# Attention middle phase: source of the K rows, the kept copies of Q and K, and the semaphores and setup weights around them

A Trainium2 kernel in raw Bass, reviewed for correctness before it was run.

## The reference

~~~python
import numpy as np
import jax
import jax.numpy as jnp
def _softmax(x, axis=-1):
    return jax.nn.softmax(x, axis=axis)
def _gelu(x):
    return jax.nn.gelu(x, approximate=True)
def _silu(x):
    return jax.nn.silu(x)
def _sigmoid(x):
    return jax.nn.sigmoid(x)
def _layernorm(x, axis=-1, eps=1e-05):
    m = jnp.mean(x, axis=axis, keepdims=True)
    v = jnp.var(x, axis=axis, keepdims=True)
    return (x - m) / jnp.sqrt(v + eps)
def _scatter_add(tgt, idx, src, axis=0):
    return tgt.at[idx].add(src)
def _segment_sum(src, seg, n):
    return jax.ops.segment_sum(src, seg, n)
kernel_name = 'mk_macaron_d1_jaxref_r4_401141'
def setup_inputs(seed: int=0):
    np.random.seed(seed)
    _w = jnp.asarray
    def _L0_attn_setup():
        import jax, jax.numpy as jnp
        import numpy as np
        B, L, D, H = (2, 512, 256, 16)
        d = D // H
        key = jax.random.key(seed)
        ks = jax.random.split(key, 6)
        X = jax.random.normal(ks[0], (B, L, D), dtype=jnp.float32)
        scale = 0.02
        Wq = scale * jax.random.normal(ks[1], (D, D), dtype=jnp.float32)
        Wk = scale * jax.random.normal(ks[2], (D, D), dtype=jnp.float32)
        Wv = scale * jax.random.normal(ks[3], (D, D), dtype=jnp.float32)
        Wc = scale * jax.random.normal(ks[4], (D, D), dtype=jnp.float32)
        Ltri = scale * jax.random.normal(ks[5], (H, d, d), dtype=jnp.float32)
        return {'X': X, 'Wq': Wq, 'Wk': Wk, 'Wv': Wv, 'Wc': Wc, 'Ltri': Ltri}
    _L0_attn_in = _L0_attn_setup()
    def _L0_ffn_setup():
        import math
        import jax, jax.numpy as jnp
        import numpy as np
        TOP_K = 2
        CAP_FACTOR = 1.25
        CLAMP = 10000.0
        key = jax.random.key(seed)
        k1, k2, k3, k4, k5 = jax.random.split(key, 5)
        B, S, D, F, E = (4, 512, 256, 1024, 8)
        std = 0.02
        return {'x': jax.random.normal(k1, (B, S, D), dtype=jnp.float32), 'Wr': jax.random.normal(k2, (D, E), dtype=jnp.float32) * std, 'W1': jax.random.normal(k3, (E, D, F), dtype=jnp.float32) * std, 'W3': jax.random.normal(k4, (E, D, F), dtype=jnp.float32) * std, 'W2': jax.random.normal(k5, (E, F, D), dtype=jnp.float32) * std}
    _L0_ffn_in = _L0_ffn_setup()
    _d = {'L0_attn_X': _L0_attn_in['X'], 'L0_attn_Wq': _L0_attn_in['Wq'], 'L0_attn_Wk': _L0_attn_in['Wk'], 'L0_attn_Wv': _L0_attn_in['Wv'], 'L0_attn_Wc': _L0_attn_in['Wc'], 'L0_attn_Ltri': _L0_attn_in['Ltri'], 'L0_ffn_Wr': _L0_ffn_in['Wr'], 'L0_ffn_W1': _L0_ffn_in['W1'], 'L0_ffn_W3': _L0_ffn_in['W3'], 'L0_ffn_W2': _L0_ffn_in['W2']}
    _x0 = _d['L0_attn_X']
    _d['L0_attn_X'] = jax.random.normal(jax.random.fold_in(jax.random.key(seed), 1), (4, 2048, 256), dtype=_x0.dtype)
    del _x0
    return _d
def reference(L0_attn_X, L0_attn_Wq, L0_attn_Wk, L0_attn_Wv, L0_attn_Wc, L0_attn_Ltri, L0_ffn_Wr, L0_ffn_W1, L0_ffn_W3, L0_ffn_W2):
    def _L0_attn_ref(X, Wq, Wk, Wv, Wc, Ltri):
        import jax, jax.numpy as jnp
        import numpy as np
        B, L, D, H = (2, 512, 256, 16)
        d = D // H
        Bsz, Lq, Dm = X.shape
        Q = (X @ Wq.T).reshape(Bsz, Lq, H, d)
        K = (X @ Wk.T).reshape(Bsz, Lq, H, d)
        V = (X @ Wv.T).reshape(Bsz, Lq, H, d)
        KV = jnp.einsum('blhd,blhe->blhde', K, V)
        KVc = jnp.cumsum(KV, axis=1)
        Y = jnp.einsum('blhd,blhde->blhe', Q, KVc)
        mask = jnp.tril(jnp.ones((1, d, d), dtype=X.dtype))
        Lm = Ltri * mask
        Bm = Lm @ jnp.swapaxes(Lm, -2, -1)
        Y = jnp.einsum('hed,blhd->blhe', Bm, Y)
        Y = Y.reshape(Bsz, Lq, Dm)
        return Y @ Wc.T
    def _L0_ffn_ref(x, Wr, W1, W3, W2):
        import math
        import jax, jax.numpy as jnp
        import numpy as np
        TOP_K = 2
        CAP_FACTOR = 1.25
        CLAMP = 10000.0
        B, S, D = x.shape
        E = Wr.shape[1]
        K = TOP_K
        T = B * S
        cap = max(1, math.ceil(T * K * CAP_FACTOR / E))
        xf = x.reshape(T, D)
        logits = jnp.clip(xf @ Wr, -CLAMP, CLAMP)
        top_v, top_i = jax.lax.top_k(logits, K)
        m = jnp.max(top_v, axis=-1, keepdims=True)
        expv = jnp.exp(top_v - m)
        top_p = expv / (jnp.sum(expv, axis=-1, keepdims=True) + 1e-12)
        Sp = T * K
        experts = top_i.reshape(Sp)
        weights = top_p.reshape(Sp)
        tokens = jnp.repeat(jnp.arange(T), K)
        oh = experts[:, None] == jnp.arange(E)[None, :]
        pos = jnp.sum(jnp.cumsum(oh.astype(jnp.int32), axis=0) * oh, axis=-1) - 1
        kept = pos < cap
        pos_safe = jnp.where(kept, pos, cap)
        xe = jnp.zeros((E, cap + 1, D), x.dtype).at[experts, pos_safe].set(xf[tokens])[:, :cap]
        h = jax.nn.silu(jnp.einsum('ecd,edf->ecf', xe, W1)) * jnp.einsum('ecd,edf->ecf', xe, W3)
        ye = jnp.einsum('ecf,efd->ecd', h, W2)
        yp = ye[experts, jnp.minimum(pos_safe, cap - 1)]
        wk = weights * kept.astype(weights.dtype)
        out = jnp.zeros((T, D), x.dtype).at[tokens].add(wk[:, None] * yp)
        return out.reshape(B, S, D)
    x = L0_attn_X
    x = x + 0.5 * _L0_ffn_ref(_layernorm(x, axis=-1), L0_ffn_Wr, L0_ffn_W1, L0_ffn_W3, L0_ffn_W2)
    x = x + _L0_attn_ref(_layernorm(x, axis=-1), L0_attn_Wq, L0_attn_Wk, L0_attn_Wv, L0_attn_Wc, L0_attn_Ltri)
    x = x + 0.5 * _L0_ffn_ref(_layernorm(x, axis=-1), L0_ffn_Wr, L0_ffn_W1, L0_ffn_W3, L0_ffn_W2)
    return x
_drawn_inputs = setup_inputs
def setup_inputs(seed=0):
    import zlib
    import numpy as np
    out = dict(_drawn_inputs(seed))
    spreads = {}
    factors = {'L0_attn_Wq': 3.036,
     'L0_attn_Wk': 2.973,
     'L0_attn_Wv': 3.026,
     'L0_attn_Wc': 2.998,
     'L0_attn_Ltri': 4.086,
     'L0_ffn_Wr': 12.063,
     'L0_ffn_W1': 3.937,
     'L0_ffn_W3': 3.898,
     'L0_ffn_W2': 3.884}
    for name, (base, spread) in spreads.items():
        noise = np.random.default_rng([zlib.crc32(name.encode()), seed]).standard_normal(out[name].shape)
        drawn = base * np.exp(spread * noise) if base else spread * noise
        out[name] = jnp.asarray(drawn.astype(out[name].dtype))
    for name, factor in factors.items():
        out[name] = (out[name] * factor).astype(out[name].dtype)
    return out
~~~

## The kernel before

This version passed the check below.

Parts that the change does not touch are left out, as marked.

~~~python
from contextlib import ExitStack
import concourse.bass as bass
from concourse import mybir
F32 = mybir.dt.float32
F32R = mybir.dt.float32r
BF16 = mybir.dt.bfloat16
I32 = mybir.dt.int32
U32 = mybir.dt.uint32
ALU = mybir.AluOpType
ACT = mybir.ActivationFunctionType
AX_X = mybir.AxisListType.X
P = 128
T = 4 * 2048
D = 256
KD = D // P
E = 8
TOPK = 2
F = 1024
KF = F // P
CAP = -(-T * TOPK * 5 // (4 * E))
H = 16
HD = D // H
HH = P // HD
NC = 4
GT = NC * P
G = T // GT
GB = 2048 // GT
TS = 256
TPE = CAP // TS
SLOTS = E * CAP
FJ = KF // 2
WCOLS = KD * 2 * F + KF * D
W2AT = KD * 2 * F
PIECES = 12
PIECE = WCOLS // PIECES
NR = 8
GR = T // (NR * P)
ROWS = T + TS
SCOLS = SLOTS // P
EPS = 1e-5
CLAMP = 10000.0
DROPPED = 1.0e6
RSQRT_SEED = float(0x5F3759DF)
VSTEP = P + HD
# ... lines 45 to 48 left out
def wait_alone(eng, sem, value, passed):
    eng.wait_ge(sem, value)
    eng.sem_inc(passed, 1)
def mm3(pe, out, a, b, first, last):
    pe.matmul(out, a[0], b[0], start=first, stop=False)
    pe.matmul(out, a[0], b[1], start=False, stop=False)
    return pe.matmul(out, a[1], b[0], start=False, stop=last)
class Memory:
    def __init__(self, nc, ctx, prefix):
        self.nc, self.ctx, self.prefix = nc, ctx, prefix
    def sb(self, name, shape, dt=F32):
        return self.ctx.enter_context(self.nc.sbuf_tensor(self.prefix + name, shape, dt))
    def ps(self, name):
        return self.ctx.enter_context(self.nc.psum_tensor(self.prefix + name, [P, 512], F32))
    def sem(self, name):
        return self.ctx.enter_context(self.nc.semaphore(self.prefix + name))
# ... lines 65 to 77 left out
class Norm:
# ... lines 79 to 104 left out
    def run(self, dve, src, dst, done):
# ... lines 106 to 108 left out
        for c in range(self.n):
            ins = dve.tensor_scalar(dst[:, c, :], src(c), self.mv[:, c, 0:1], self.rstd[:, c:c + 1],
                                    ALU.subtract, ALU.mult)
        ins.then_inc(done, 1)
class Router:
    def __init__(self, m, k, n, turn_banks, lg_bank, rank_bank, table, bufs, xnT=None, at=0):
        self.k, self.n, self.table = k, n, table
        self.turn_banks, self.lg_bank, self.rank_bank = turn_banks, lg_bank, rank_bank
        self.LG_AT, self.RANK_AT = at, at + n * E
        self.xnT = m.sb("r_xnT", [P, KD, n * P]) if xnT is None else xnT
        self.lg = m.sb("r_lg", [P, n, E])
        self.top = m.sb("r_top", [P, n, 8])
# ... lines 121 to 159 left out
    def transposes(self, pe, g, xn):
        pe.wait_ge(self.xn_ready, g + 1)
        for b in range(self.n // 2):
# ... lines 163 to 165 left out
            for c in range(2):
                for h in range(KD):
                    at = (h * 2 + c) * P
                    ins = pe.transpose(bank[:, at:at + P], xn[:, 2 * b + c, h * P:(h + 1) * P], self.k.ident[:])
            ins.then_inc(self.turned, 1)
    def keep_xnT(self, act, g):
        for b in range(self.n // 2):
            act.wait_ge(self.turned, self.n // 2 * g + b + 1)
            bank = self.turn_banks[b % len(self.turn_banks)]
            act.activation(self.xnT[:, :, b * 2 * P:(b + 1) * 2 * P],
                           bank[:].rearrange("p (h t) -> p h t", h=KD), ACT.Copy).then_inc(self.xnT_ready, 1)
    def logits(self, pe, g):
        pe.wait_ge(self.xnT_ready, self.n // 2 * (g + 1))
# ... lines 179 to 184 left out
    def choose(self, dve, g):
# ... lines 186 to 192 left out
        dve.drain()
        dve.tensor_tensor(self.diff[:], self.top[:, :, 1], self.top[:, :, 0], ALU.subtract).then_inc(self.diff_ready, 1)
        for c in range(n):
            dve.max_index(self.topi[:, c, :], self.top[:, c, :], self.lg[:, c, :])
# ... lines 197 to 237 left out
    def place_rest(self, dve, g, b, entered):
# ... lines 239 to 249 left out
        token = self.k.token[:].rearrange("p (g c) -> p g c", c=n)
        token = token[:, g] if isinstance(g, int) else token[:, bass.ds(g, 1)].rearrange("p o c -> p (o c)")
        dve.tensor_copy(entry[:, :, :, 0].bitcast(I32), token.unsqueeze(2).broadcast_to([P, n, TOPK]))
        dve.tensor_scalar(entry[:, :, :, 1], self.prob[:], 0.5, None, ALU.mult)
# ... lines 254 to 274 left out
        dve.drain()
        dve.tensor_scalar(cnti, cnti, TS.bit_length() - 1, None, ALU.logical_shift_right)
        dve.drain()
        dve.tensor_scalar(cnt, cnti, 1.0, None, ALU.max)
        dve.drain()
        dve.tensor_copy(ntile[:], cnt)
        dve.tensor_tensor_scan(scan, cnt, zero, 0.0, ALU.add, ALU.add)
        dve.memset(first_tile[:, 0:1], 0.0)
        dve.drain()
        dve.tensor_copy(first_tile[:, 1:E + 1], scan)
class Setup:
    def __init__(self, m, k, inputs, bank_b, bank_m):
        self.k, self.inputs, self.pb, self.pm = k, inputs, bank_b, bank_m
        self.raw_qk = m.sb("su_raw_qk", [P, KD, 2 * D])
        self.raw_vk = m.sb("su_raw_vk", [P, KD, 2 * D])
        self.wc = m.sb("su_wc", [P, KD, D])
        self.lt = m.sb("su_lt", [P, KD, HD])
        self.low = m.sb("su_low", [P, P])
        self.lbd = m.sb("su_lbd", [P, KD, P])
        self.bbd = m.sb("su_bbd", [P, KD, P])
        self.wr_loaded, self.loads = m.sem("su_wr_loaded"), m.sem("su_loads")
        self.masks0, self.masks = m.sem("su_masks0"), m.sem("su_masks")
        self.split, self.tri_ready = m.sem("su_split"), m.sem("su_tri_ready")
        self.bbd_made, self.bbd_ready = m.sem("su_bbd_made"), m.sem("su_bbd_ready")
        self.fold_made = m.sem("su_fold_made")
    def load_router(self, q):
        q.dma_start(self.k.wr[:], self.inputs["wr"].rearrange("(k p) n -> p k n", p=P)).then_inc(self.wr_loaded, 16)
    def load(self, q):
        inputs, loads = self.inputs, self.loads
        def by_k(w):
            return w.rearrange("(k p) n -> p k n", p=P)
        q.dma_start(self.raw_qk[:, :, 0:D], by_k(inputs["wqT"])).then_inc(loads, 16)
        q.dma_start(self.raw_qk[:, :, D:2 * D], by_k(inputs["wkT"])).then_inc(loads, 16)
        q.dma_start(self.raw_vk[:, :, 0:D], by_k(inputs["wvT"])).then_inc(loads, 16)
        q.dma_start(self.raw_vk[:, :, D:2 * D], by_k(inputs["wkT"])).then_inc(loads, 16)
        q.dma_start(self.wc[:], by_k(inputs["wcT"])).then_inc(loads, 16)
        q.dma_start(self.lt[:], inputs["ltriT"].rearrange("(a h) k e -> (h k) a e", a=KD)).then_inc(loads, 16)
    def make_masks(self, pool):
        k, masks0 = self.k, self.masks0
        pool.memset(k.ident[:], 0.0)
        pool.memset(k.before[:], 1.0)
        pool.memset(k.causal[:], 1.0)
        pool.memset(k.heads[:], 1.0)
        pool.iota(k.expert_i[:], pattern=[[1, E]], base=0, channel_multiplier=0)
        pool.iota(k.region_i[:], pattern=[[CAP, E]], base=0, channel_multiplier=0)
        pool.iota(k.later_i[:], pattern=[[0, G // GB], [1, GB]], base=0, channel_multiplier=0)
        pool.iota(k.token[:], pattern=[[P, T // P]], base=0, channel_multiplier=1)
        pool.iota(k.spare[:], pattern=[[P, TS // P]], base=T, channel_multiplier=1)
        pool.memset(k.ones[:], 1.0).then_inc(masks0, 1)
        pool.wait_ge(masks0, 1)
        pool.affine_select(out=k.ident[:], in_=k.ident[:], compare_op=ALU.not_equal, fill=1.0,
                           base=0, pattern=[[-1, P]], channel_multiplier=1)
        pool.affine_select(out=k.before[:], in_=k.before[:], compare_op=ALU.is_ge, fill=0.0,
# ... lines 328 to 335 left out
        pool.wait_ge(masks0, 3)
        pool.tensor_copy(k.same_head[:].rearrange("p (h e) -> p h e", e=HD),
                         k.heads[:].unsqueeze(2).broadcast_to([P, HH, HD])).then_inc(self.masks, 1)
    def numbers(self, dve):
        k = self.k
        dve.wait_ge(self.masks0, 1)
        dve.tensor_copy(k.expert[:], k.expert_i[:])
        dve.tensor_copy(k.region[:], k.region_i[:])
        dve.tensor_scalar(k.later[:], k.later_i[:].rearrange("p a b -> p (a b)"), 0.5, None, ALU.is_gt)
    def spread_tri(self, dve):
        k = self.k
        dve.wait_ge(self.masks, 1)
        dve.tensor_tensor(self.low[:], k.causal[:], k.same_head[:], ALU.mult)
        dve.drain()
        dve.wait_ge(self.loads, 16 * 6)
        for a in range(KD):
            dve.tensor_tensor(self.lbd[:, a, :].rearrange("p (h e) -> p h e", e=HD),
                              self.low[:].rearrange("p (h e) -> p h e", e=HD),
                              self.lt[:, a, :].unsqueeze(1).broadcast_to([P, HH, HD]),
                              ALU.mult).then_inc(self.tri_ready, 1)
    def low_parts(self, dve):
        k = self.k
        dve.wait_ge(self.split, 2)
        dve.tensor_tensor(k.wqk[1][:], self.raw_qk[:], k.wqk[0][:].bitcast(F32), ALU.subtract)
        dve.tensor_tensor(k.wvk[1][:], self.raw_vk[:], k.wvk[0][:].bitcast(F32), ALU.subtract)
        dve.wait_ge(self.split, 3)
        dve.tensor_tensor(k.fold[1][:].rearrange("p a n -> p (a n)"), self.pm[:],
                          k.fold[0][:].bitcast(F32).rearrange("p a n -> p (a n)"), ALU.subtract)
    def high_parts(self, act):
        k = self.k
        act.wait_ge(self.loads, 16 * 6)
        act.activation(k.wqk[0][:], self.raw_qk[:], ACT.Copy).then_inc(self.split, 1)
        act.activation(k.wvk[0][:], self.raw_vk[:], ACT.Copy).then_inc(self.split, 1)
        act.wait_ge(self.bbd_made, 1)
        act.activation(self.bbd[:], self.pb[:, 0:KD * P].rearrange("p (a n) -> p a n", a=KD),
                       ACT.Copy).then_inc(self.bbd_ready, 1)
        act.wait_ge(self.fold_made, 1)
        act.activation(k.fold[0][:], self.pm[:].rearrange("p (a n) -> p a n", a=KD), ACT.Copy).then_inc(self.split, 1)
    def fold_heads(self, pe):
        pe.wait_ge(self.tri_ready, KD)
        for a in range(KD):
            ins = pe.matmul(self.pb[:, a * P:(a + 1) * P], self.lbd[:, a, :], self.lbd[:, a, :], start=True, stop=True)
        ins.then_inc(self.bbd_made, 1)
        pe.wait_ge(self.bbd_ready, 1)
        for a in range(KD):
            ins = pe.matmul(self.pm[:, a * D:(a + 1) * D], self.bbd[:, a, :], self.wc[:, a, :], start=True, stop=True)
        ins.then_inc(self.fold_made, 1)
def piece(t, q):
    return t[:, q * PIECE:(q + 1) * PIECE]
def load_expert(sp, w, e, raw, raw_loaded, n):
    w1, w3, w2 = w
    pick = (lambda t: t[e]) if isinstance(e, int) else (lambda t: t[bass.ds(e, 1)].rearrange("o a b -> (o a) b"))
    for q in range(PIECES):
        wait(sp, raw_loaded[q % 2], 16 * (PIECES // 2 * n + q // 2))
        if q * PIECE < W2AT:
            kk, col = divmod(q * PIECE, 2 * F)
            src = pick(w1 if col < F else w3)[kk * P:(kk + 1) * P, col % F:col % F + PIECE]
            dst = piece(raw, q)
        else:
            row = (q * PIECE - W2AT) // D * P
            src = pick(w2)[row:row + PIECE // D * P, :].rearrange("(k p) d -> p k d", p=P)
            dst = piece(raw, q).rearrange("p (k d) -> p k d", d=D)
        sp.dma_start(dst, src).then_inc(raw_loaded[q % 2], 16)
def wait_raw(eng, raw_loaded, n, q=None):
    if q is None:
        for b in range(2):
            eng.wait_ge(raw_loaded[b], 16 * (PIECES // 2) * (n + 1))
    else:
        eng.wait_ge(raw_loaded[q % 2], 16 * (PIECES // 2 * n + q // 2 + 1))
def route_phase(nc, k, attention, x_in, xn_out, x1_out, out, tables, w, slot_a, raw, raw_loaded, tiles_out):
    ntile, first_tile = tiles_out
    with ExitStack() as ctx:
# ... lines 408 to 424 left out
        def group(t, g):
            return t[g] if isinstance(g, int) else t[bass.ds(g, 1)].rearrange("o p c d -> p (o c) d")
        def rounds(eng, step):
            for s in range(2):
# ... lines 429 to 432 left out
        with nc.Block() as block:
# ... lines 434 to 455 left out
            def _(act):
# ... lines 457 to 472 left out
                wait_raw(act, raw_loaded, 0)
                act.activation(slot_a[0][:], raw[:], ACT.Copy).then_inc(w_high, 1)
                act.wait_ge(cleared, 16 * 5)
                for s in range(2):
# ... lines 477 to 479 left out
            def _(dve):
# ... lines 481 to 508 left out
                dve.wait_ge(w_high, 1)
                dve.tensor_tensor(slot_a[1][:], raw[:], slot_a[0][:].bitcast(F32), ALU.subtract).then_inc(w_low, 1)
                r.tiles(dve, ntile, first_tile)
            @block.gpsimd
# ... lines 513 to 535 left out
def expert_phase(nc, k, name, xn, acc, table, w, slot_a, raw, raw_loaded, tiles, loaded):
    ntile, first_tile = tiles
    with ExitStack() as ctx:
# ... lines 539 to 547 left out
        xrow = m.sb("xrow", [P, 2, D])
        xT = [m.sb("xT_hi", [P, KD, TS], F32R), m.sb("xT_lo", [P, KD, TS], F32R)]
        gate = m.sb("gate", [P, 2, 512])
        hid = m.sb("hid", [P, 2, 512])
# ... lines 552 to 556 left out
        psy = m.ctx.enter_context(nc.psum_tensor(name + "psy", [P, 2, 512], F32))
# ... lines 558 to 588 left out
        with nc.Block() as block:
# ... lines 590 to 655 left out
            def _(pe):
                pe.nop().then_inc(x_turned, 1)
                pe.nop().then_inc(y_made, 1)
                def turn(n_loaded):
                    pe.wait_ge(x_loaded, n_loaded)
                    for half in range(KD):
                        for sub in range(2):
                            at = half * TS + sub * P
                            ins = pe.transpose(psx[:, at:at + P], xrow[:, sub, half * P:(half + 1) * P], k.ident[:])
                    ins.then_inc(x_turned, 1)
                def tile(e, s, t, g):
# ... lines 667 to 675 left out
                    for j in range(FJ):
                        pe.wait_ge(hid_ready, 4 * g + j + 1)
                        for fi in range(2):
                            f = 2 * j + fi
                            for ps, base in ((ps1[j % 2], 0), (ps3[j % 2], F)):
                                for kk in range(KD):
                                    ins = mm3(pe, ps[:, fi * TS:(fi + 1) * TS], wt(kk * 2 * F + base + f * P),
                                              (xT[0][:, kk, :], xT[1][:, kk, :]), kk == 0, kk == KD - 1)
                        ins.then_inc(h_made, 1)
                    turn(32 * g + 64)
                    pe.wait_ge(y_kept, g + 1)
                    for j in range(FJ):
                        pe.wait_ge(h_ready, 4 * g + j + 1)
                        for fi in range(2):
                            f = 2 * j + fi
                            for sub in range(2):
                                at = f * TS + sub * P
                                ins = mm3(pe, psy[:, sub, 0:D], (h[0][:, at:at + P], h[1][:, at:at + P]), w2t(f),
                                          f == 0, f == KF - 1)
                    ins.then_inc(y_made, 1)
# ... lines 696 to 700 left out
            def _(act):
                def high_w(e, s, q):
                    wait_raw(act, raw_loaded, e + loaded - 1, q)
                    act.activation(piece(slots[1 - s][0], q), piece(raw, q), ACT.Copy).then_inc(w_high, 1)
                def high_x(n):
                    act.wait_ge(x_turned, n)
                    act.activation(xT[0][:], psx[:].rearrange("p (k t) -> p k t", k=KD), ACT.Copy).then_inc(x_high, 1)
                def tile(e, s, t, g):
                    if first_of(t):
                        act.wait_ge(y_made, g + 1)
                    for j in range(FJ):
# ... lines 712 to 714 left out
                        act.wait_ge(hid_ready, 4 * g + j + 3)
                        act.activation(h[0][:, j * 512:(j + 1) * 512], hid[:, j % 2, :], ACT.Copy).then_inc(h_high, 1)
                        if first_of(t):
                            for q in with_pair[j]:
# ... lines 719 to 725 left out
                    for sub in range(2):
                        ins = act.activation(yrow[:, sub, :], psy[:, sub, 0:D], ACT.Copy, scale=y_weight[:, sub:sub + 1])
                    ins.then_inc(y_kept, 1)
                    if first_of(t):
# ... lines 730 to 734 left out
            def _(dve):
                dve.nop().then_inc(hid_ready, 2)
                dve.nop().then_inc(w_low, PIECES)
                def low_w(e, s, q):
                    dve.wait_ge(w_high, PIECES * e + q + 1)
                    dve.tensor_tensor(piece(slots[1 - s][1], q), piece(raw, q), piece(slots[1 - s][0], q).bitcast(F32),
                                      ALU.subtract).then_inc(w_low, 1)
                def low_x(n):
                    dve.wait_ge(x_high, n)
                    dve.tensor_tensor(xT[1][:], psx[:].rearrange("p (k t) -> p k t", k=KD), xT[0][:].bitcast(F32),
                                      ALU.subtract).then_inc(x_ready, 1)
                def tile(e, s, t, g):
                    for j in range(FJ):
# ... lines 748 to 752 left out
                        dve.tensor_tensor(h[1][:, at], hid[:, j % 2, :], h[0][:, at].bitcast(F32),
                                          ALU.subtract).then_inc(h_ready, 1)
                        if first_of(t):
                            for q in with_pair[j]:
# ... lines 757 to 761 left out
                low_x(1)
                experts(dve, tile)
def middle_phase(nc, k, x1_in, xn_out, x2_out, table, tiles_out):
    ntile, first_tile = tiles_out
    with ExitStack() as ctx:
        m = Memory(nc, ctx, "mi_")
        x1 = m.sb("x1", [P, 2, NC, D])
        shared = m.sb("xn", [P, NC * D])
        xn = shared[:].rearrange("p (c d) -> p c d", c=NC)
        xT = [m.sb("xT_hi", [P, KD, GT], F32R), m.sb("xT_lo", [P, KD, GT], F32R)]
        qT = m.sb("qT", [P, KD, GT])
        qkT = [m.sb("qkT_hi", [P, 2 * KD, GT], F32R), m.sb("qkT_lo", [P, 2 * KD, GT], F32R)]
        qx = [[m.sb(f"qx{b}_{part}", [P, KD, HH, P], F32R) for part in ("hi", "lo")] for b in range(2)]
        vpad = [m.sb(f"vpad{b}", [P, KD * HH * P + P]) for b in range(2)]
        kt = [m.sb(f"kt{b}", [P, D]) for b in range(2)]
        prob = [m.sb(f"prob{b}", [P, H, P]) for b in range(2)]
        state = [m.sb(f"state{b}", [P, KD, P]) for b in range(2)]
        update = m.sb("update", [P, KD, P])
        yT = [m.sb("yT_hi", [P, KD, P], F32R), m.sb("yT_lo", [P, KD, P], F32R)]
        xn2 = m.sb("xn2", [P, NC, D])
        sc = [m.ps("sc0"), m.ps("sc1")]
        wide = [m.ps("wide0"), m.ps("wide1")]
        vk, yt, kv, op = m.ps("vk"), m.ps("yt"), m.ps("kv"), m.ps("op")
        norm1, norm2 = Norm(m, "n1", NC), Norm(m, "n2", NC)
        r = Router(m, k, NC, wide, op, op, table, 2, xnT=shared[:].rearrange("p (h t) -> p h t", h=KD), at=D)
        x_loaded = m.sem("x_loaded")
        norm1_ready = m.sem("norm1_ready")
        xn_ready = m.sem("xn_ready")
        norm2_ready = m.sem("norm2_ready")
        turned = m.sem("turned")
        x_high = m.sem("x_high")
        xT_ready = m.sem("xT_ready")
        qk_made = m.sem("qk_made")
        q_kept = m.sem("q_kept")
        qk_high = m.sem("qk_high")
        qk_low = m.sem("qk_low")
        qx_ready = m.sem("qx_ready")
        vk_made = m.sem("vk_made")
        vk_kept = m.sem("vk_kept")
        sc_made = m.sem("sc_made")
        prob_ready = m.sem("prob_ready")
        kv_made = m.sem("kv_made")
        state_ready = m.sem("state_ready")
        fresh = m.sem("fresh")
        y_made = m.sem("y_made")
        y_high = m.sem("y_high")
        y_ready = m.sem("y_ready")
        o_made = m.sem("o_made")
# ... lines 810 to 814 left out
        def group(t, g):
            return t[g] if isinstance(g, int) else t[bass.ds(g, 1)].rearrange("o p c d -> p (o c) d")
        def rounds(eng, step):
            step(0, 0, True, False)
# ... lines 819 to 824 left out
        with nc.Block() as block:
            @block.sync
            def _(sp):
# ... lines 828 to 835 left out
                def step(g, s, first, last):
                    if not first:
                        store_x2(g - 1, 1 - s)
                    if not last:
                        if first:
                            wait_alone(sp, norm1_ready, 1, k.passed)
                        else:
                            wait_alone(sp, r.xn_ready, g, k.passed)
                            wait_alone(sp, x2_stored, 16 * g, k.passed)
                        load(g + 1, 1 - s)
                    if not first:
                        store_xn2(g - 1)
                load(0, 0)
                rounds(sp, step)
                store_x2(G - 1, 1)
                store_xn2(G - 1)
                sp.wait_ge(x2_stored, 16 * G)
                sp.wait_ge(xn2_stored, 16 * G)
            @block.gpsimd
            def _(pool):
                def set_out(g, c):
                    wait(pool, sc_made, 4 * (NC * g + c - 1))
                    for half in range(KD):
                        pool.wait_ge(qk_high, 2 * KD * g + half + 1)
                        pool.wait_ge(qk_low, 2 * KD * g + half + 1)
                        for part in range(2):
                            ins = pool.tensor_tensor(
                                qx[c % 2][part][:, half],
                                qkT[part][:, half, c * P:(c + 1) * P].bitcast(F32).unsqueeze(1).broadcast_to([P, HH, P]),
                                k.heads[:].unsqueeze(2).broadcast_to([P, HH, P]), ALU.mult)
                        ins.then_inc(qx_ready, 1)
                def step(g, s, first, last):
                    for c in range(1, NC):
                        set_out(g, c)
                    if not (isinstance(g, int) and g < 2):
                        r.enter(pool, g - 2, s)
                    if not last:
                        set_out(g + 1, 0)
# ... lines 874 to 881 left out
            @block.tensor
            def _(pe):
                def turn(g):
                    pe.wait_ge(xn_ready, g + 1)
                    for b in range(2):
                        for c in range(2):
                            for h in range(KD):
                                at = (h * 2 + c) * P
                                ins = pe.transpose(wide[b][:, at:at + P], xn[:, 2 * b + c, h * P:(h + 1) * P], k.ident[:])
                        ins.then_inc(turned, 1)
                def project_qk(g):
                    pe.wait_ge(xT_ready, 2 * g + 2)
                    for n in range(2 * KD):
                        if n >= 2:
                            pe.wait_ge(q_kept, KD * g + n - 1)
                        for kk in range(KD):
                            cols = slice(n * P, (n + 1) * P)
                            ins = mm3(pe, wide[n % 2][:], (k.wqk[0][:, kk, cols], k.wqk[1][:, kk, cols]),
                                      (xT[0][:, kk, :], xT[1][:, kk, :]), kk == 0, kk == KD - 1)
                        ins.then_inc(qk_made, 1)
                def project_vk(g, c):
                    wait(pe, vk_kept, 2 * (NC * g + c))
                    rows = slice(c * P, (c + 1) * P)
                    for kk in range(KD):
                        ins = mm3(pe, vk[:], (xT[0][:, kk, rows], xT[1][:, kk, rows]),
                                  (k.wvk[0][:, kk, :], k.wvk[1][:, kk, :]), kk == 0, kk == KD - 1)
                    ins.then_inc(vk_made, 1)
                def scores(g, c, quarters):
                    for q in quarters:
                        half, u = q // 2, 16 * g + 4 * c + q
                        if c == 0 and q % 2 == 0:
                            pe.wait_ge(qk_high, 2 * KD * g + KD + half + 1)
                            pe.wait_ge(qk_low, 2 * KD * g + KD + half + 1)
                        if q % 2 == 0:
                            pe.wait_ge(qx_ready, KD * (NC * g + c) + half + 1)
                        wait(pe, prob_ready, u - 1)
                        heads = slice((q % 2) * 4, (q % 2) * 4 + 4)
                        mm3(pe, sc[q % 2][:], [t[:, KD + half, c * P:(c + 1) * P] for t in qkT],
                            [t[:, half, heads, :] for t in qx[c % 2]], True, True).then_inc(sc_made, 1)
                def vdiag(c, half):
                    at = half * HH * P
                    return vpad[c % 2][:, at:at + HH * VSTEP].rearrange("p (h x) -> p h x", x=VSTEP)[:, :, 0:HD]
                def update_state(g, c):
                    pe.wait_ge(vk_kept, 2 * (NC * g + c + 1))
                    wait(pe, state_ready, NC * g + c)
                    for half in range(KD):
                        ins = pe.matmul(kv[:, half * P:(half + 1) * P], kt[c % 2][:, half * P:(half + 1) * P],
                                        vdiag(c, half), start=True, stop=True)
                    ins.then_inc(kv_made, 1)
                def attend_state(g, c):
                    wait(pe, state_ready, NC * g + c)
                    if c == 0:
                        pe.wait_ge(fresh, g + 1)
                    wait(pe, y_ready, NC * g + c)
                    for half in range(KD):
                        pe.matmul(yt[:, half * P:(half + 1) * P], state[c % 2][:, half, :],
                                  qT[:, half, c * P:(c + 1) * P], start=(half == 0), stop=False)
                def attend_chunk(g, c):
                    for half in range(KD):
                        out = yt[:, half * P:(half + 1) * P]
                        for hh in range(HH):
# ... lines 943 to 948 left out
                def project_out(g, c):
                    pe.wait_ge(y_ready, NC * g + c + 1)
                    wait(pe, x2_ready, NC * g + c)
                    for half in range(KD):
                        ins = mm3(pe, op[:, 0:D], (yT[0][:, half, :], yT[1][:, half, :]),
                                  (k.fold[0][:, half, :], k.fold[1][:, half, :]), half == 0, half == KD - 1)
                    ins.then_inc(o_made, 1)
                def step(g, s, first, last):
                    project_vk(g, 0)
                    scores(g, 0, (0, 1))
                    if not first:
                        project_out(g - 1, 3)
                    scores(g, 0, (2, 3))
                    for c in range(NC):
                        update_state(g, c)
                        if not first and c >= 2:
                            pe.wait_ge(x2_ready, NC * g + c)
                            if c == 2:
                                r.logits(pe, g - 1)
                            else:
                                r.ranks(pe, g - 1)
                        if c == 0:
                            pe.wait_ge(q_kept, KD * (g + 1))
                        attend_state(g, c)
                        if not last and c == 3:
                            project_qk(g + 1)
                        attend_chunk(g, c)
                        if not first and c == 1:
                            pe.wait_ge(qk_low, 2 * KD * (g + 1))
                            r.transposes(pe, g - 1, xn2)
                        if c < NC - 1:
                            project_vk(g, c + 1)
                            scores(g, c + 1, (0, 1))
                            if not last and c == 2:
                                turn(g + 1)
                            if not first and c == 2:
                                pe.wait_ge(r.chosen_ready, g)
                            project_out(g, c)
                            scores(g, c + 1, (2, 3))
                    if not first:
                        pe.wait_ge(r.rank_read, g)
                turn(0)
                project_qk(0)
# ... lines 992 to 996 left out
                r.ranks(pe, G - 1)
                r.count(pe, G)
            @block.scalar
            def _(act):
                def keep_vk(g, c):
                    act.wait_ge(vk_made, NC * g + c + 1)
                    wait(act, y_made, KD * (NC * g + c - 1))
                    dst = vpad[c % 2]
                    for half in range(KD):
                        at = half * HH * P
                        ins = act.activation(
                            dst[:, at:at + HH * VSTEP].rearrange("p (h x) -> p h x", x=VSTEP)[:, :, 0:HD],
                            vk[:, half * P:(half + 1) * P].rearrange("p (h e) -> p h e", e=HD), ACT.Copy)
                    ins.then_inc(vk_kept, 1)
                    act.activation(kt[c % 2][:], vk[:, D:2 * D], ACT.Copy).then_inc(vk_kept, 1)
                def high_x(g):
                    for b in range(2):
                        act.wait_ge(turned, 2 * g + b + 1)
                        act.activation(xT[0][:, :, b * 2 * P:(b + 1) * 2 * P],
                                       wide[b][:].rearrange("p (h t) -> p h t", h=KD), ACT.Copy).then_inc(x_high, 1)
                def high_qk(g):
                    for n in range(2 * KD):
                        act.wait_ge(qk_made, 2 * KD * g + n + 1)
                        if n < KD:
                            act.activation(qT[:, n, :], wide[n % 2][:], ACT.Copy).then_inc(q_kept, 1)
                            act.wait_ge(q_kept, KD * g + n + 1)
                            act.activation(qkT[0][:, n, :], qT[:, n, :], ACT.Copy).then_inc(qk_high, 1)
                        else:
                            act.activation(qkT[0][:, n, :], wide[n % 2][:], ACT.Copy).then_inc(qk_high, 1)
                def norm_x1(g, s):
                    act.wait_ge(norm1_ready, g + 1)
                    norm1.scaled(act, lambda c: x1[:, s, c, :], xn, xn_ready)
                def norm_x2(g, s):
                    act.wait_ge(norm2_ready, g + 1)
                    wait(act, xn2_stored, 16 * g)
                    norm2.scaled(act, lambda c: x1[:, s, c, :], xn2, r.xn_ready)
                def step(g, s, first, last):
                    keep_vk(g, 0)
                    for c in range(NC):
                        if not last and c == 2:
                            wait(act, r.lg_made, g)
                            norm_x1(g + 1, 1 - s)
                        if not last and c == 3:
# ... lines 1040 to 1042 left out
                        act.activation(yT[0][:], yt[:, 0:KD * P].rearrange("p (a t) -> p a t", a=KD),
                                       ACT.Copy).then_inc(y_high, 1)
                        if not first and c == 1:
                            r.keep_xnT(act, g - 1)
# ... lines 1047 to 1063 left out
            def _(dve):
# ... lines 1065 to 1071 left out
                def advance(g, c):
                    dve.wait_ge(kv_made, NC * g + c + 1)
                    dve.tensor_tensor(update[:], kv[:, 0:KD * P].rearrange("p (a t) -> p a t", a=KD),
                                      k.same_head[:].unsqueeze(1).broadcast_to([P, KD, P]), ALU.mult)
                    dve.drain()
                    wait(dve, y_made, KD * (NC * g + c))
                    dve.tensor_tensor(state[(c + 1) % 2][:], state[c % 2][:], update[:], ALU.add).then_inc(state_ready, 1)
                def low_y(g, c):
                    dve.wait_ge(y_high, NC * g + c + 1)
                    dve.tensor_tensor(yT[1][:], yt[:, 0:KD * P].rearrange("p (a t) -> p a t", a=KD),
                                      yT[0][:].bitcast(F32), ALU.subtract).then_inc(y_ready, 1)
                def add_out(g, s, c):
                    dve.wait_ge(o_made, NC * g + c + 1)
                    dve.tensor_tensor(x1[:, s, c, :], op[:, 0:D], x1[:, s, c, :], ALU.add).then_inc(x2_ready, 1)
                def low_x(g):
                    for b in range(2):
                        dve.wait_ge(x_high, 2 * g + b + 1)
                        cols = slice(b * 2 * P, (b + 1) * 2 * P)
                        dve.tensor_tensor(xT[1][:, :, cols], wide[b][:].rearrange("p (h t) -> p h t", h=KD),
                                          xT[0][:, :, cols].bitcast(F32), ALU.subtract).then_inc(xT_ready, 1)
                def low_qk(g, parts):
                    for n in parts:
                        dve.wait_ge(qk_high, 2 * KD * g + n + 1)
                        dve.tensor_tensor(qkT[1][:, n, :], qT[:, n, :] if n < KD else wide[n % 2][:], qkT[0][:, n, :].bitcast(F32),
                                          ALU.subtract).then_inc(qk_low, 1)
                def moments_x1(g, s):
                    dve.wait_ge(x_loaded, 16 * g + 16)
                    wait(dve, xn_ready, g)
                    for c in range(NC):
                        norm1.statistics(dve, x1[:, s, c, :], c)
                    norm1.moments(dve, norm1_ready)
                def stats_x2(g, s, c):
                    dve.wait_ge(x2_ready, NC * g + c + 1)
                    if c == NC - 1:
                        wait(dve, r.xn_ready, g)
                    norm2.statistics(dve, x1[:, s, c, :], c)
                def step(g, s, first, last, i):
                    at = slice(g, g + 1) if isinstance(g, int) else bass.ds(g, 1)
                    wait(dve, state_ready, NC * g)
                    dve.tensor_scalar(state[0][:], state[0][:], k.later[:, at], None, ALU.mult).then_inc(fresh, 1)
# ... lines 1112 to 1160 left out
class Constants:
    def __init__(self, m, wr_dram):
        self.wr_dram = wr_dram
        self.ident = m.sb("ident", [P, P])
        self.before = m.sb("before", [P, P], BF16)
        self.ones = m.sb("ones", [P, P], BF16)
        self.causal = m.sb("causal", [P, P])
        self.heads = m.sb("heads", [P, HH])
        self.same_head = m.sb("same_head", [P, P])
        self.expert_i = m.sb("expert_i", [P, E], I32)
        self.region_i = m.sb("region_i", [P, E], I32)
        self.later_i = m.sb("later_i", [P, G // GB, GB], I32)
        self.token = m.sb("token", [P, T // P], I32)
        self.spare = m.sb("spare", [P, TS // P], I32)
        self.expert = m.sb("expert", [P, E])
        self.region = m.sb("region", [P, E])
        self.later = m.sb("later", [P, G])
        self.passed = m.sem("passed")
        self.wr = m.sb("wr", [P, KD, E])
        self.wqk = [m.sb(f"wqk{i}", [P, KD, 2 * D], F32R) for i in range(2)]
        self.wvk = [m.sb(f"wvk{i}", [P, KD, 2 * D], F32R) for i in range(2)]
        self.fold = [m.sb(f"fold{i}", [P, KD, D], F32R) for i in range(2)]
def macaron(nc, x, wqT, wkT, wvT, wcT, ltriT, wr, w1, w3, w2, out):
    xn = nc.dram_tensor("normed_rows", (ROWS, D), F32).ap()
    x1 = nc.dram_tensor("x1", (ROWS, D), F32).ap()
    tables = [nc.dram_tensor(f"table{i}", (SLOTS, 2), F32).ap() for i in range(2)]
    weights = (w1, w3, w2)
    with ExitStack() as ctx:
        m = Memory(nc, ctx, "c_")
        k = Constants(m, wr)
        slot_a = [m.sb("wa_hi", [P, WCOLS], F32R), m.sb("wa_lo", [P, WCOLS], F32R)]
        raw_loaded = [m.sem(f"raw_loaded{b}") for b in range(2)]
        tiles = [(m.sb(f"ntile{i}", [P, E], I32), m.sb(f"first{i}", [P, E + 1], I32)) for i in range(2)]
        attention = dict(wqT=wqT, wkT=wkT, wvT=wvT, wcT=wcT, ltriT=ltriT, wr=wr)
        with ExitStack() as early:
            raw = early.enter_context(nc.sbuf_tensor("raw1", [P, WCOLS], F32))
# ... lines 1197 to 1199 left out
        with ExitStack() as late:
            raw = late.enter_context(nc.sbuf_tensor("raw2", [P, WCOLS], F32))
            expert_phase(nc, k, "e2_", xn, out, tables[1], weights, slot_a, raw, raw_loaded, tiles[1], 2 + E)
def kernel(L0_attn_X, L0_attn_Wq, L0_attn_Wk, L0_attn_Wv, L0_attn_Wc, L0_attn_Ltri,
# ... lines 1204 to 1208 left out
    arrays = {
        "x": np.asarray(L0_attn_X).reshape(T, D),
        "wqT": np.asarray(L0_attn_Wq).T, "wkT": np.asarray(L0_attn_Wk).T,
        "wvT": np.asarray(L0_attn_Wv).T, "wcT": np.asarray(L0_attn_Wc).T,
        "ltriT": np.asarray(L0_attn_Ltri).transpose(0, 2, 1),
        "wr": np.asarray(L0_ffn_Wr), "w1": np.asarray(L0_ffn_W1),
# ... lines 1215 to 1218 left out
    args = [nc.dram_tensor(n, a.shape, mybir.dt.from_np(a.dtype), kind="ExternalInput").ap()
            for n, a in arrays.items()]
    out = nc.dram_tensor("out", (ROWS, D), F32, kind="ExternalOutput").ap()
# ... lines 1222 to 1225 left out
~~~

## The change

The middle phase projected K twice: once transposed for the scores and once as rows beside V for the state update. This version projects K once. It keeps the transposed result in full precision in `kT`, and makes the row form with two TensorE transposes per chunk into the second half of the `vk` bank. The joint V and K weight pair shrinks to V alone, one setup load goes away, and Q and K share one keep-then-split path counted by `qk_kept`. Waits that the new path already covers are removed.

~~~diff
--- before.py
+++ after.py
@@ -285,9 +285,9 @@
 class Setup:
     def __init__(self, m, k, inputs, bank_b, bank_m):
         self.k, self.inputs, self.pb, self.pm = k, inputs, bank_b, bank_m
         self.raw_qk = m.sb("su_raw_qk", [P, KD, 2 * D])
-        self.raw_vk = m.sb("su_raw_vk", [P, KD, 2 * D])
+        self.raw_v = m.sb("su_raw_v", [P, KD, D])
         self.wc = m.sb("su_wc", [P, KD, D])
         self.lt = m.sb("su_lt", [P, KD, HD])
         self.low = m.sb("su_low", [P, P])
         self.lbd = m.sb("su_lbd", [P, KD, P])
@@ -304,10 +304,9 @@
         def by_k(w):
             return w.rearrange("(k p) n -> p k n", p=P)
         q.dma_start(self.raw_qk[:, :, 0:D], by_k(inputs["wqT"])).then_inc(loads, 16)
         q.dma_start(self.raw_qk[:, :, D:2 * D], by_k(inputs["wkT"])).then_inc(loads, 16)
-        q.dma_start(self.raw_vk[:, :, 0:D], by_k(inputs["wvT"])).then_inc(loads, 16)
-        q.dma_start(self.raw_vk[:, :, D:2 * D], by_k(inputs["wkT"])).then_inc(loads, 16)
+        q.dma_start(self.raw_v[:], by_k(inputs["wvT"])).then_inc(loads, 16)
         q.dma_start(self.wc[:], by_k(inputs["wcT"])).then_inc(loads, 16)
         q.dma_start(self.lt[:], inputs["ltriT"].rearrange("(a h) k e -> (h k) a e", a=KD)).then_inc(loads, 16)
     def make_masks(self, pool):
         k, masks0 = self.k, self.masks0
@@ -346,9 +345,9 @@
         k = self.k
         dve.wait_ge(self.masks, 1)
         dve.tensor_tensor(self.low[:], k.causal[:], k.same_head[:], ALU.mult)
         dve.drain()
-        dve.wait_ge(self.loads, 16 * 6)
+        dve.wait_ge(self.loads, 16 * 5)
         for a in range(KD):
             dve.tensor_tensor(self.lbd[:, a, :].rearrange("p (h e) -> p h e", e=HD),
                               self.low[:].rearrange("p (h e) -> p h e", e=HD),
                               self.lt[:, a, :].unsqueeze(1).broadcast_to([P, HH, HD]),
@@ -356,17 +355,17 @@
     def low_parts(self, dve):
         k = self.k
         dve.wait_ge(self.split, 2)
         dve.tensor_tensor(k.wqk[1][:], self.raw_qk[:], k.wqk[0][:].bitcast(F32), ALU.subtract)
-        dve.tensor_tensor(k.wvk[1][:], self.raw_vk[:], k.wvk[0][:].bitcast(F32), ALU.subtract)
+        dve.tensor_tensor(k.wv[1][:], self.raw_v[:], k.wv[0][:].bitcast(F32), ALU.subtract)
         dve.wait_ge(self.split, 3)
         dve.tensor_tensor(k.fold[1][:].rearrange("p a n -> p (a n)"), self.pm[:],
                           k.fold[0][:].bitcast(F32).rearrange("p a n -> p (a n)"), ALU.subtract)
     def high_parts(self, act):
         k = self.k
-        act.wait_ge(self.loads, 16 * 6)
+        act.wait_ge(self.loads, 16 * 5)
         act.activation(k.wqk[0][:], self.raw_qk[:], ACT.Copy).then_inc(self.split, 1)
-        act.activation(k.wvk[0][:], self.raw_vk[:], ACT.Copy).then_inc(self.split, 1)
+        act.activation(k.wv[0][:], self.raw_v[:], ACT.Copy).then_inc(self.split, 1)
         act.wait_ge(self.bbd_made, 1)
         act.activation(self.bbd[:], self.pb[:, 0:KD * P].rearrange("p (a n) -> p a n", a=KD),
                        ACT.Copy).then_inc(self.bbd_ready, 1)
         act.wait_ge(self.fold_made, 1)
@@ -772,9 +771,10 @@
         qT = m.sb("qT", [P, KD, GT])
         qkT = [m.sb("qkT_hi", [P, 2 * KD, GT], F32R), m.sb("qkT_lo", [P, 2 * KD, GT], F32R)]
         qx = [[m.sb(f"qx{b}_{part}", [P, KD, HH, P], F32R) for part in ("hi", "lo")] for b in range(2)]
         vpad = [m.sb(f"vpad{b}", [P, KD * HH * P + P]) for b in range(2)]
-        kt = [m.sb(f"kt{b}", [P, D]) for b in range(2)]
+        kT = m.sb("kT", [P, KD, GT])
+        krow = [m.sb(f"krow{b}", [P, D]) for b in range(2)]
         prob = [m.sb(f"prob{b}", [P, H, P]) for b in range(2)]
         state = [m.sb(f"state{b}", [P, KD, P]) for b in range(2)]
         update = m.sb("update", [P, KD, P])
         yT = [m.sb("yT_hi", [P, KD, P], F32R), m.sb("yT_lo", [P, KD, P], F32R)]
@@ -791,9 +791,9 @@
         turned = m.sem("turned")
         x_high = m.sem("x_high")
         xT_ready = m.sem("xT_ready")
         qk_made = m.sem("qk_made")
-        q_kept = m.sem("q_kept")
+        qk_kept = m.sem("qk_kept")
         qk_high = m.sem("qk_high")
         qk_low = m.sem("qk_low")
         qx_ready = m.sem("qx_ready")
         vk_made = m.sem("vk_made")
@@ -855,9 +855,8 @@
             def _(pool):
                 def set_out(g, c):
                     wait(pool, sc_made, 4 * (NC * g + c - 1))
                     for half in range(KD):
-                        pool.wait_ge(qk_high, 2 * KD * g + half + 1)
                         pool.wait_ge(qk_low, 2 * KD * g + half + 1)
                         for part in range(2):
                             ins = pool.tensor_tensor(
                                 qx[c % 2][part][:, half],
@@ -892,9 +891,9 @@
                 def project_qk(g):
                     pe.wait_ge(xT_ready, 2 * g + 2)
                     for n in range(2 * KD):
                         if n >= 2:
-                            pe.wait_ge(q_kept, KD * g + n - 1)
+                            pe.wait_ge(qk_kept, 2 * KD * g + n - 1)
                         for kk in range(KD):
                             cols = slice(n * P, (n + 1) * P)
                             ins = mm3(pe, wide[n % 2][:], (k.wqk[0][:, kk, cols], k.wqk[1][:, kk, cols]),
                                       (xT[0][:, kk, :], xT[1][:, kk, :]), kk == 0, kk == KD - 1)
@@ -902,16 +901,19 @@
                 def project_vk(g, c):
                     wait(pe, vk_kept, 2 * (NC * g + c))
                     rows = slice(c * P, (c + 1) * P)
                     for kk in range(KD):
-                        ins = mm3(pe, vk[:], (xT[0][:, kk, rows], xT[1][:, kk, rows]),
-                                  (k.wvk[0][:, kk, :], k.wvk[1][:, kk, :]), kk == 0, kk == KD - 1)
+                        mm3(pe, vk[:, 0:D], (xT[0][:, kk, rows], xT[1][:, kk, rows]),
+                            (k.wv[0][:, kk, :], k.wv[1][:, kk, :]), kk == 0, kk == KD - 1)
+                    if c == 0:
+                        pe.wait_ge(qk_kept, 2 * KD * (g + 1))
+                    for half in range(KD):
+                        ins = pe.transpose(vk[:, D + half * P:D + (half + 1) * P], kT[:, half, rows], k.ident[:])
                     ins.then_inc(vk_made, 1)
                 def scores(g, c, quarters):
                     for q in quarters:
                         half, u = q // 2, 16 * g + 4 * c + q
                         if c == 0 and q % 2 == 0:
-                            pe.wait_ge(qk_high, 2 * KD * g + KD + half + 1)
                             pe.wait_ge(qk_low, 2 * KD * g + KD + half + 1)
                         if q % 2 == 0:
                             pe.wait_ge(qx_ready, KD * (NC * g + c) + half + 1)
                         wait(pe, prob_ready, u - 1)
@@ -924,9 +926,9 @@
                 def update_state(g, c):
                     pe.wait_ge(vk_kept, 2 * (NC * g + c + 1))
                     wait(pe, state_ready, NC * g + c)
                     for half in range(KD):
-                        ins = pe.matmul(kv[:, half * P:(half + 1) * P], kt[c % 2][:, half * P:(half + 1) * P],
+                        ins = pe.matmul(kv[:, half * P:(half + 1) * P], krow[c % 2][:, half * P:(half + 1) * P],
                                         vdiag(c, half), start=True, stop=True)
                     ins.then_inc(kv_made, 1)
                 def attend_state(g, c):
                     wait(pe, state_ready, NC * g + c)
@@ -966,16 +968,13 @@
                             if c == 2:
                                 r.logits(pe, g - 1)
                             else:
                                 r.ranks(pe, g - 1)
-                        if c == 0:
-                            pe.wait_ge(q_kept, KD * (g + 1))
                         attend_state(g, c)
                         if not last and c == 3:
                             project_qk(g + 1)
                         attend_chunk(g, c)
                         if not first and c == 1:
-                            pe.wait_ge(qk_low, 2 * KD * (g + 1))
                             r.transposes(pe, g - 1, xn2)
                         if c < NC - 1:
                             project_vk(g, c + 1)
                             scores(g, c + 1, (0, 1))
@@ -1007,23 +1006,21 @@
                         ins = act.activation(
                             dst[:, at:at + HH * VSTEP].rearrange("p (h x) -> p h x", x=VSTEP)[:, :, 0:HD],
                             vk[:, half * P:(half + 1) * P].rearrange("p (h e) -> p h e", e=HD), ACT.Copy)
                     ins.then_inc(vk_kept, 1)
-                    act.activation(kt[c % 2][:], vk[:, D:2 * D], ACT.Copy).then_inc(vk_kept, 1)
+                    act.activation(krow[c % 2][:], vk[:, D:2 * D], ACT.Copy).then_inc(vk_kept, 1)
                 def high_x(g):
                     for b in range(2):
                         act.wait_ge(turned, 2 * g + b + 1)
                         act.activation(xT[0][:, :, b * 2 * P:(b + 1) * 2 * P],
                                        wide[b][:].rearrange("p (h t) -> p h t", h=KD), ACT.Copy).then_inc(x_high, 1)
                 def high_qk(g):
                     for n in range(2 * KD):
                         act.wait_ge(qk_made, 2 * KD * g + n + 1)
-                        if n < KD:
-                            act.activation(qT[:, n, :], wide[n % 2][:], ACT.Copy).then_inc(q_kept, 1)
-                            act.wait_ge(q_kept, KD * g + n + 1)
-                            act.activation(qkT[0][:, n, :], qT[:, n, :], ACT.Copy).then_inc(qk_high, 1)
-                        else:
-                            act.activation(qkT[0][:, n, :], wide[n % 2][:], ACT.Copy).then_inc(qk_high, 1)
+                        whole = (qT, kT)[n // KD][:, n % KD, :]
+                        act.activation(whole, wide[n % 2][:], ACT.Copy).then_inc(qk_kept, 1)
+                        act.wait_ge(qk_kept, 2 * KD * g + n + 1)
+                        act.activation(qkT[0][:, n, :], whole, ACT.Copy).then_inc(qk_high, 1)
                 def norm_x1(g, s):
                     act.wait_ge(norm1_ready, g + 1)
                     norm1.scaled(act, lambda c: x1[:, s, c, :], xn, xn_ready)
                 def norm_x2(g, s):
@@ -1091,9 +1088,9 @@
                                           xT[0][:, :, cols].bitcast(F32), ALU.subtract).then_inc(xT_ready, 1)
                 def low_qk(g, parts):
                     for n in parts:
                         dve.wait_ge(qk_high, 2 * KD * g + n + 1)
-                        dve.tensor_tensor(qkT[1][:, n, :], qT[:, n, :] if n < KD else wide[n % 2][:], qkT[0][:, n, :].bitcast(F32),
+                        dve.tensor_tensor(qkT[1][:, n, :], (qT, kT)[n // KD][:, n % KD, :], qkT[0][:, n, :].bitcast(F32),
                                           ALU.subtract).then_inc(qk_low, 1)
                 def moments_x1(g, s):
                     dve.wait_ge(x_loaded, 16 * g + 16)
                     wait(dve, xn_ready, g)
@@ -1177,9 +1174,9 @@
         self.later = m.sb("later", [P, G])
         self.passed = m.sem("passed")
         self.wr = m.sb("wr", [P, KD, E])
         self.wqk = [m.sb(f"wqk{i}", [P, KD, 2 * D], F32R) for i in range(2)]
-        self.wvk = [m.sb(f"wvk{i}", [P, KD, 2 * D], F32R) for i in range(2)]
+        self.wv = [m.sb(f"wv{i}", [P, KD, D], F32R) for i in range(2)]
         self.fold = [m.sb(f"fold{i}", [P, KD, D], F32R) for i in range(2)]
 def macaron(nc, x, wqT, wkT, wvT, wcT, ltriT, wr, w1, w3, w2, out):
     xn = nc.dram_tensor("normed_rows", (ROWS, D), F32).ap()
     x1 = nc.dram_tensor("x1", (ROWS, D), F32).ap()
~~~

## The check

The check is the build for the chip, then a run in the instruction-level simulator with its race detector on. The run must end, and the outputs must be finite and agree with the reference within bounds. The ways it can end:

A. it passes
B. a data race: two accesses to the same memory (SBUF, PSUM or DRAM) that nothing orders, a PSUM bank conflict among them
C. a semaphore race: a wait that different increments can meet, or an increment or clear that is not ordered with a wait and can change what the wait sees
D. deadlock or hang: instructions wait on each other for ever, whether the build finds the cycle, the simulator stops, or the run times out
E. NaN or inf turns up in an output or on the way
F. wrong values: finite, but they differ from the reference by more than the check allows
G. a read of memory that was never written or still holds another tile's data, or an access out of bounds
H. the build refuses the kernel: no space, an operand or instruction that the hardware rules do not allow, or a check of the builder such as low-precision accumulation
I. the chip stops the program with an error

## The review, before the run

**`kT` (new, one buffer for all groups) is the riskiest place.**
- ACT writes it in `high_qk(g)` and reads it back there for `qkT[0]`. PE reads it in the transposes of `project_vk(g, 0..3)`, and DVE reads it in `low_qk(g, 2..3)`.
- Write before PE read: `pe.wait_ge(qk_kept, 2 * KD * (g + 1))` stands before the first transpose of each group. ACT adds 4 per group, so 4(g+1) means all four copies are done.
- Write before DVE read: DVE waits on `qk_high`. ACT raises it only after its own `act.wait_ge(qk_kept, 2 * KD * g + n + 1)`, which is the count just after copy n.
- Overwrite against PE: the last transposes, `project_vk(g, 3)`, are issued in the c==2 trip. `project_qk(g + 1)` follows in c==3, and ACT starts only on its `qk_made`. `qT` already relied on the same ordering.
- Overwrite against DVE: `scores(g, 0, ...)` makes PE wait for `qk_low` of 4g+3 and 4g+4. PE has therefore seen all of DVE's reads before it raises the next `qk_made`.

**`wide` banks, where waits were dropped.**
- DVE used to read `wide` for K; now only ACT's copy into `whole` does.
- Inside `project_qk`, n=2 waits for 4g+1 and n=3 for 4g+2. Those counts cover copies 0 and 1 out of the same banks.
- The next writer is `r.transposes` at c==1, or `turn(1)` at c==2 in the first step. Both follow `project_vk(g, 0)`, which waited for all four copies.
- The removed `qk_low` wait at c==1 was redundant, because `scores(g, 0, (2, 3))` already waits for 4g+4.
- DVE's `low_x` reads of `wide` end before `project_qk`, through `xT_ready`.
- `turn(g + 1)` still follows `r.logits`, which waits on `xnT_ready`.

**Other dropped waits.**
- Pool and PE no longer wait on `qk_high`. DVE waits on `qk_high` of part n before it raises `qk_low` for n, so ACT's write of `qkT[0]` is ordered through DVE. `project_out` already depends on this kind of chain for `yT[0]` through `y_ready`.
- `attend_state` reads `qT` without its own wait. The earlier `qk_kept` wait in the same step is stronger than the old one.

**`vk` bank.**
- V accumulates in columns 0:256 with start on kk==0 and stop on the last product. Only then do the transposes write columns 256:512.
- The transposes may clear written bits over the bank, but V's group is closed and its data stays. The next group starts afresh.
- `vk_made` rides on the last transpose, one per chunk. `vk_kept` still rises by 2 per chunk, matching `2 * (NC * g + c)`.
- `krow` is protected as `kt` was, by the `y_made` wait in `keep_vk`.

**Deadlock.**
- The new edge makes PE at `project_vk(g, 0)` wait for ACT to finish `high_qk(g)`.
- ACT must run `high_qk(g)` before its `yT` copy of chunk 3 in step g-1. PE already needed copies 0 and 1 before that chunk's `attend_chunk`. So `high_qk(g)` precedes `keep_vk(g, 0)` in ACT's order.
- Copies 2 and 3 need only `qk_made`, which PE has already issued.

**Setup.**
- The loads are wq, wk, wv, wc and ltri. That is five, and both visible waits say `16 * 5`.
- `raw_v` and `wv` are both [P, KD, D]. `split` still reaches 2 and then 3.

**Shapes and space.**
- n=2 and 3 use columns 256:512 of `wqk`, which is K. Thus `kT[:, half, rows]` is features by tokens, and its transpose lands at `D + half * P` as tokens by features, the old row layout.
- `wv` saves 4 KiB per partition and `kT` adds 2·512·4 = 4 KiB, so the middle phase needs what it did before.

**Numerics.** `kT` is an fp32 copy of the three-product sum. The fp32 transpose uses the same form as that of `xn`. The low part is subtracted from the same values as before.

**Least trust:** the overwrite of the single `kT` buffer by `high_qk(g + 1)`, and any use of an old name or of six loads in code not shown.

A 90%, B 3%, C 1%, D 2%, E 0.5%, F 1%, G 0.5%, H 1.5%, I 0.5%
Forecast: A.

## The result

The version passed the check.

## Why

No run with a part left out is shown. The evidence is two passes, one before the change and one after. The slips named below were not run.

**`kT` has one buffer for all groups.** ACT fills it in `high_qk(g)` and reads it back there for `qkT[0]`; PE and DVE read it too.
- ACT adds 4 to `qk_kept` per group. `pe.wait_ge(qk_kept, 2 * KD * (g + 1))` waits for 4(g+1), so all four copies are done before the first transpose of group g.
- The last transposes of group g come from `project_vk(g, c + 1)` in the trip c = 2. `project_qk(g + 1)` stands in the trip c = 3, and ACT overwrites only after its `qk_made`. Matmuls complete in program order, as the Trainium skill states in "TensorE: Matmul & The Clock Gate".
- DVE's reads are over by then. In `scores(g, 0, ...)` PE waited for `qk_low` of 4g+3 and 4g+4.
- The argument rests on `project_vk(g, 3)` standing before `project_qk(g + 1)` in PE's order, so moving either call would mean making it again.

**The counter changed its step.** The old `q_kept` rose by 2 per group; `qk_kept` rises by 4. The wait became `2 * KD * g + n - 1`, so n = 2 waits for 4g+1 and n = 3 for 4g+2. With the factor `KD * g` kept, n = 2 would wait for 2g+1. For g ≥ 1 that is already met by the 4g counts of earlier groups, and the matmul could write `wide[0]` while ACT was still reading it.

**Dropped waits.**
- Pool and PE no longer wait for `qk_high`. DVE waits for it before it computes the low part and raises `qk_low`, so ACT's write is ordered through DVE. `project_out` has the same shape: it waits for `y_ready` and reads `yT[0]`, which ACT wrote.
- `attend_state` reads `qT` behind the stronger wait in `project_vk(g, 0)`, at the top of the same step.
- The `qk_low` wait ahead of `r.transposes` guarded DVE's reads of `wide`. `low_qk` now reads `qT` and `kT` instead, and ACT's copies out of `wide` are covered by the `qk_kept` wait in `project_vk(g, 0)`.

**The `vk` bank.**
- V's six products per chunk finish in columns 0 to 255 before the transposes write columns 256 to 511.
- Transposes placed between the two `kk` rounds could have cleared V's written bits, if they open with the start flag; the second round would then overwrite instead of adding.
- The one `vk_made` per chunk rides on the last transpose, so ACT does not read the bank while PE still writes it. An early increment on V's last product would have opened that overlap.

**Deadlock.** PE now waits at `project_vk(g, 0)` for ACT's copies. In code order, PE's `project_qk(g)` comes before `attend_chunk(g - 1, 3)`, and its n = 2 and n = 3 need ACT's copies 0 and 1. ACT must therefore reach `high_qk(g)` before its `yT` copy of that chunk, or the old version would already have stopped. Copies 2 and 3 follow in the same loop and need only `qk_made`.

**Setup.** Five loads give 80, and the visible waits say `16 * 5`. A wait left at `16 * 6` would never have been met.

**Layout and space.** `kT[:, half, rows]` is features by tokens, and its transpose gives the old row layout. `wv` frees 4 KiB per partition, and `kT` takes 4 KiB.

The exact call of `high_qk` in ACT's step is inferred from the surrounding order. The pass does not show how close the numbers come to the bounds, nor whether the change saves time.

## On a chip

The pass does not show timing on a chip. For K, `low_qk` now reads two SBUF inputs where one was in PSUM, and the Trainium skill's SBUF page says such an instruction contends with a GpSimd instruction that reads SBUF, as `set_out` does. Whether the chip's fp32 transposes and float32r products match the simulator's bits rests on nothing shown.

## The review in hindsight

The forecast was right. The deciding step was to treat the single `kT` as the main risk and close both directions: the write before the reads through `qk_kept` at 4(g+1) for PE and `qk_high` for DVE, and the overwrite after the reads through `qk_low`, PE's program order and `qk_made`.

The second useful step was the deadlock argument. It did not need the left-out body of ACT's `c == 3` branch, because the version before ran to its end with waits inside `project_qk` that already force `high_qk(g)` ahead of the `yT` copy of chunk 3.

Each dropped wait was replaced by a named wait that covers it, rather than accepted because the author removed it. The counts in `project_qk` were checked with numbers, which is where a changed step per group would have shown. No real flaw is visible in the steps that carry the forecast.

## What to carry to other kernels

When a semaphore comes to count more events per trip, recompute every wait on it: a factor left at the old step can be met by earlier trips and guard nothing. When a wait is removed, name the wait or explicit drain that still covers the same write or read, directly or through another engine that itself waited, or show that the access it guarded is gone. When a single buffer replaces recomputed data, find its last reader on every engine and show that the next write starts after it. When two results share a PSUM bank and the same partitions, and the second opens with the start flag, close the first accumulation group before the second one writes; and unless the writer waits for the reader in between, let the reader wait for the last write.
